# A change to a kernel

A Trainium2 kernel in raw Bass. Each change is traced through the code before it is run; then its result is given, and at the end why.

## The inputs

From the reference program:

~~~python
kernel_name = 'mk_sandwich_d1_jaxref_r4_866f90'
~~~

The reference program's inputs, by name, type and shape:

~~~text
L0_attn_hidden_states: float32 [8, 512, 512]
L0_attn_q_w: float32 [512, 512]
L0_attn_q_b: float32 [512]
L0_attn_k_w: float32 [32, 512]
L0_attn_k_b: float32 [32]
L0_attn_v_w: float32 [32, 512]
L0_attn_v_b: float32 [32]
L0_attn_o_w: float32 [512, 512]
L0_attn_o_b: float32 [512]
L0_ffn_router_weight: float32 [8, 512]
L0_ffn_gate_up_proj: float32 [8, 704, 512]
L0_ffn_down_proj: float32 [8, 512, 352]
L0_ffn_sh_gate_w: float32 [1408, 512]
L0_ffn_sh_up_w: float32 [1408, 512]
L0_ffn_sh_down_w: float32 [512, 1408]
L0_ffn_shared_gate_w: float32 [1, 512]
~~~

## The kernel

This version passes the check below. Parts that the changes do not touch are left out, as marked.

~~~python
import concourse.bass as bass
from concourse import mybir
from contextlib import ExitStack
F32 = mybir.dt.float32
F32R = mybir.dt.float32r
BF16 = mybir.dt.bfloat16
I32 = mybir.dt.int32
U32 = mybir.dt.uint32
ALU = mybir.AluOpType
ACT = mybir.ActivationFunctionType
AX_X = mybir.AxisListType.X
P = 128
S = 512
NB = 8
D = 512
C = D // P
QT = S // P
H = 16
HD = D // H
# ... lines 20 to 27 left out
TS = 512
# ... lines 29 to 32 left out
PLACE_COLUMN = [sum(PLACE_BLOCKS[:p]) for p in range(len(PLACE_WIDTH) + 1)]
# ... lines 34 to 36 left out
PLACE_OF = [*range(LOOPED), FULL, 8, FULL + 6, 9, FULL + 5, 10, FULL + 4, 11, FULL + 3, 12, FULL + 2, 13, FULL + 1, 14, 15]
# ... lines 38 to 57 left out
        self.engine, self.sem, self.n = engine, sem, 0
# ... lines 59 to 62 left out
class InverseStd:
    STEPS = 4 * NEWTON + 1
# ... lines 65 to 99 left out
    def refine(self, n):
        zero, three_halves = self.constants[:, 0, :], self.constants[:, 1, :]
        a, b, y = self.t[:, 0, :], self.t[:, 1, :], self.t[:, 2, :]
        at = self.STEPS * n
        self.nc.gpsimd.wait_ge(self.guessed, n + 1)
        def step(out, in0, in1, op):
            nonlocal at
            at += 1
            self.nc.gpsimd.tensor_tensor(out, in0, in1, op).then_inc(self.newton, 1)
            self.nc.gpsimd.wait_ge(self.newton, at)
# ... lines 110 to 117 left out
def build_attention(nc, x, wq, wvk, wo, wr, qb, vkb, ob, x1_out, xn_out, xnT_out, logits, idf, idb, mask, norm_constants):
    ctx = ExitStack()
    with ctx:
# ... lines 121 to 136 left out
        xn2 = sb("xn2", [P, QT, D])
# ... lines 138 to 142 left out
        Qs = sb("Qs", [QK + 1, H, S], F32R)
        KsS = sb("KsS", [QK, S], F32R)
        KsT = sb("KsT", [QK + 1, S], F32R)
        V = sb("V", [P, QT, HD])
        ones_f = sb("ones_f", [P, QT, HD])
# ... lines 148 to 157 left out
        bank = [ctx.enter_context(nc.psum_tensor(f"at_bank{i}", [P, 512], F32)) for i in range(8)]
        S_ps, T_ps = bank[0:3], bank[4:7]
        AV_ps, F_ps = bank[3], bank[7]
        xn2_moved = sem("xn2_moved")
        w_in, w_hi, w_split = [sem("w_in0"), sem("w_in1"), xn2_moved, sem("w_in3")], sem("w_hi"), sem("w_split")
        WEIGHTS = [(x_res[:, :, 0:2 * HD], wvk_s, wvk), (y[:], wq_s, wq), (xn2[:], wo_s, wo),
                   (x_res[:, :, 2 * HD:2 * HD + R], wr_s, wr)]
        b_in = sem("b_in")
        x_in_s, x_res_s = sem("x_in_s"), sem("x_res_s")
        q_moved = [sem(f"q_moved{c}") for c in range(C)]
        q_spilled = [sem(f"q_spilled{c}") for c in range(C)]
        kS_moved, kT_moved = sem("kS_moved"), sem("kT_moved")
        row_moved = [sem(f"row_moved{r}") for r in range(2)]
        q_dram = nc.dram_tensor("q_dram", (2, C, P, S), F32, kind="Internal").ap()
        x1_stored, xnT_stored = sem("x1_stored"), sem("xnT_stored")
        scores, rows_ps, shifted = sem("scores"), sem("rows_ps"), sem("shifted")
        summed, mixed, projected = sem("summed"), sem("mixed"), sem("projected")
        xT1_ps, qkv_ps, v_ps, xT2_ps = sem("xT1_ps"), sem("qkv_ps"), sem("v_ps"), sem("xT2_ps")
        rt_ps, lg_ps = sem("rt_ps"), sem("lg_ps")
        vk_scaled, vk_high, max_ready = sem("vk_scaled"), sem("vk_high"), sem("max_ready")
        sums_taken, inverted, spread, mixed_taken = sem("sums_taken"), sem("inverted"), sem("spread"), sem("mixed_taken")
        xT1_lo, xT2_lo, qkv_lo, v_ready, y_ready, lg_ready = (sem("xT1_lo"), sem("xT2_lo"), sem("qkv_lo"),
                                                              sem("v_ready"), sem("y_ready"), sem("lg_ready"))
        pt_ready, row_taken, OT_hi = sem("pt_ready"), sem("row_taken"), sem("OT_hi")
        xT1_hi, xT2_hi, qkv_hi, lgT_ready = sem("xT1_hi"), sem("xT2_hi"), sem("qkv_hi"), sem("lgT_ready")
        x_normed, y_normed, xn_ready = sem("x_normed"), sem("y_normed"), sem("xn_ready")
        pt_masked, OT_lo, x1_ready, made = sem("pt_masked"), sem("OT_lo"), sem("x1_ready"), sem("made")
        S_UNITS = [((2, 0), (0, (QT - 1) * P)), ((3, 0),), ((1, 0),)]
        T_UNITS = [((0, 0),), ((3, 0), (1, P)), ((2, 0),)]
        TOFF = [0, (QT + 1) * P, 2 * QT * P, QT * P]
        TFROM = [0, QT * P, 2 * QT * P]
        TW = [QT * P, QT * P, 2 * P]
# ... lines 190 to 196 stand in the diff
            return not isinstance(n, int) or 0 <= n < NB
        def group(b, s, steps):
            n = b if s >= HG + 1 else b - 1
            return (n, steps[s]) if s in steps and has(n) else (None, None)
        block = ctx.enter_context(nc.Block())
        def turns(engine, turn):
            turn(0)
            turn(1)
            with engine.Fori(2, NB - 2) as b:
                turn(b)
            for b in range(NB - 2, NB + 2):
                turn(b)
        def seq(dram, b):
            return dram[bass.ds(b, 1)].rearrange("o p t d -> p (o t) d")
        @block.sync
        def _(sp):
            sp.dma_start(x_in[:], seq(x, 0)).then_inc(x_in_s, 16)
            for part, (staged, _, dram) in enumerate(WEIGHTS[0:2]):
                sp.dma_start(staged, dram).then_inc(w_in[part], 16)
            sp.dma_start(qb_s[:], qb).then_inc(b_in, 16)
            sp.dma_start(vkb_s[:], vkb).then_inc(b_in, 16)
            sp.dma_start(ob_s[:], ob.partition_broadcast(P)).then_inc(b_in, 16)
            for part, (staged, _, dram) in enumerate(WEIGHTS[2:4]):
                sp.dma_start(staged, dram).then_inc(w_in[2 + part], 16)
            def spill_q(n, c):
                sp.wait_ge(qkv_lo, 5 * n + 2 + c)
                for half in range(2):
                    sp.dma_start(q_dram[half, c], q_h[c % 2][half][:].bitcast(F32)).then_inc(q_spilled[c], 16)
            def move_k(n, Ks, moved):
                for at, half in ((0, 0), (1, 0), (2, 1)):
                    sp.dma_start(Ks[HD * at:HD * at + HD, :].bitcast(F32),
                                  vk_h[half][HD:2 * HD, :].bitcast(F32)).then_inc(moved, 16)
            def move_q(n, c):
                if has(n - 1):
                    sp.wait_ge(shifted, 3 * (H * (n - 1) + HG * (c + 1)))
                sp.wait_ge(q_spilled[c], 32 * n + 32)
                for at, half in ((0, 0), (1, 1), (2, 0)):
                    sp.dma_start(Qs[HD * at:HD * at + HD, HG * c:HG * (c + 1), :].bitcast(F32),
# ... lines 235 to 237 left out
            sp.wait_ge(qkv_lo, 1)
            move_k(0, KsS, kS_moved)
            move_k(0, KsT, kT_moved)
            spill_q(0, 0)
            spill_q(0, 1)
            move_q(0, 0)
            move_q(0, 1)
            sp.wait_ge(w_split, 6)
            def move_row(b, s):
                n, h = head(b, s, 1)
                if has(n):
                    sp.wait_ge(row_taken, H * n + h + 1)
                    sp.dma_start(Qs[QK:QK + 1, h, :].bitcast(F32),
                                 row[:, h % 2, :].bitcast(F32)).then_inc(row_moved[h % 2], 16)
            def turn(b):
                for s in range(H):
                    if s == H - 1 and has(b + 1):
                        sp.wait_ge(scores, 3 * H * (b + 1))
                        move_k(b + 1, KsS, kS_moved)
                    move_row(b, s)
                    if s == 0 and has(b):
                        spill_q(b, 2)
                    if s == 1 and has(b):
                        move_q(b, 2)
                        spill_q(b, 3)
                    if s == 2 and has(b):
                        if has(b - 1):
# ... lines 265 to 271 stand in the diff
                                         xT[half][:].bitcast(F32)).then_inc(xnT_stored, 16)
                        sp.dma_start(seq(xn_out, b - 2), xn2[:]).then_inc(xn2_moved, 16)
                    if s == 6 and has(b - 1):
                        if has(b - 2):
                            sp.wait_ge(x1_ready, QT * (b - 1))
                        sp.dma_start(x_res[:], seq(x, b - 1)).then_inc(x_res_s, 16)
                    if s == 11 and has(b + 2):
                        sp.wait_ge(xT1_ps, C * (b + 2))
                        sp.dma_start(x_in[:], seq(x, b + 2)).then_inc(x_in_s, 16)
                    if s == 13 and has(b + 1):
                        spill_q(b + 1, 0)
                    if s == 14:
                        if has(b + 1):
                            move_q(b + 1, 0)
                            spill_q(b + 1, 1)
                        if has(b - 1):
                            sp.wait_ge(x1_ready, QT * b)
                            sp.dma_start(seq(x1_out, b - 1), y[:]).then_inc(x1_stored, 16)
                    if s == 15 and has(b + 1):
                        move_q(b + 1, 1)
            turns(sp, turn)
            sp.wait_ge(x1_stored, 16 * NB)
            sp.wait_ge(xnT_stored, 32 * NB)
            sp.wait_ge(xn2_moved, 16 * NB + 16)
        @block.tensor
        def _(pe):
# ... lines 298 to 313 left out
            def transpose_maxima(n, h):
                pe.wait_ge(max_ready, 3 * (H * n + h) + 3)
                nc.tensor.transpose(AV_ps[0:QT, 0:P], nmax[:, h % 2, :], idf[:]).then_inc(rows_ps, 1)
            def query_scores(b, s):
# ... lines 318 to 321 left out
                n, h = head(b, s, 1)
                for units in ((0,), (1, 2)):
                    for u in units:
                        if has(n):
                            pe.wait_ge(max_ready, 3 * (H * n + h) + u + 1)
# ... lines 327 to 334 left out
            def key_scores(n, h, before):
                if h == 0:
                    pe.wait_ge(kT_moved, 48 * n + 48)
                pe.wait_ge(row_moved[h % 2], 8 * H * n + 16 * (h // 2) + 16)
                for tb, tiles in enumerate(T_UNITS):
                    if has(before[0]):
                        pe.wait_ge(pt_ready, 3 * (H * before[0] + before[1]) + tb + 1)
                    for j, col in tiles:
                        w = (QT - j) * P
                        last = nc.tensor.matmul(T_ps[tb][:, col:col + w], KsT[:, j * P:(j + 1) * P], Qs[:, h, j * P:S],
                                                start=((j, col) == tiles[0]), stop=((j, col) == tiles[-1]))
                    last.then_inc(shifted, 1)
            def over_keys(weights, g, tiles):
                for j in tiles:
                    for k in range(HG):
                        last = nc.tensor.matmul(AV_ps[HD * k:HD * k + HD, j * P:S], weights[:, j, :],
                                                PT[g % 2][:, k, TOFF[j]:TOFF[j] + (QT - j) * P],
                                                start=(j == 0), stop=(j == QT - 1), tile_position=(0, HD * k))
                return last
            def begin_values(b, s):
                n, g = group(b, s, SUM_STEP)
                if g is not None:
                    pe.wait_ge(pt_masked, H * n + HG * (g + 1))
                    if g > 0:
                        pe.wait_ge(mixed_taken, C * n + g)
                    elif has(n - 1):
# ... lines 361 to 381 stand in the diff
                    if has(b):
                        pe.wait_ge(qkv_lo, 5 * b + 5)
                else:
                    pe.wait_ge(xT2_lo, C * n + c)
                transpose_x(xn2, c, F_ps, xT2_ps)
            def x_to_columns(n, c):
                if c == 0:
                    pe.wait_ge(x_normed, QT * n + QT)
                    pe.wait_ge(v_ready, n)
                    if has(n - 2):
                        pe.wait_ge(y_ready, QT * (n - 1))
                else:
                    pe.wait_ge(xT1_lo, C * n + c)
                transpose_x(x_in, c, F_ps, xT1_ps)
            def first_filler(b, s):
                if s in Q_STEP:
                    n = b if s == 0 else b + 1
# ... lines 399 to 414 stand in the diff
                    last.then_inc(lg_ps, 1)
                if 5 <= s < 5 + QT and has(b - 1):
                    i = s - 5
                    if i > 0:
                        pe.wait_ge(y_ready, QT * (b - 1) + i)
# ... lines 420 to 426 stand in the diff
                            last = nc.tensor.matmul(F_ps[:], OT[j][:, c, i * P:(i + 1) * P], wo_s[k][:, c, :],
                                                    start=(c == 0 and n == 0), stop=(c == C - 1 and n == 2))
                    last.then_inc(projected, 1)
                if s in (9, 10) and has(b + 1):
                    x_to_columns(b + 1, 2 * s - 18)
                if s == 11 and has(b + 1):
# ... lines 433 to 446 stand in the diff
                                                idf[0:HD, 0:HD], start=True, stop=True)
                    last.then_inc(v_ps, 1)
            pe.wait_ge(made, 3)
            pe.wait_ge(x_normed, QT)
            for c in range(C):
                transpose_x(x_in, c, bank[4 + c], xT1_ps)
            pe.wait_ge(xT1_lo, C)
            pe.wait_ge(w_split, 3)
            project_vk(bank[0])
            pe.wait_ge(w_split, 4)
            for c in range(C - 1):
# ... lines 458 to 485 stand in the diff
        def _(dve):
            def low_x(n, c, ps, hi_sem, lo_sem):
                dve.wait_ge(hi_sem, C * n + c + 1)
                nc.vector.tensor_tensor(xT[1][:, c, :], ps[:], xT[0][:, c, :].bitcast(F32),
                                        ALU.subtract).then_inc(lo_sem, 1)
            def low_vk(n):
                dve.wait_ge(qkv_hi, 5 * n + 1)
                if has(n - 1):
                    dve.wait_ge(kS_moved, 48 * n)
                    dve.wait_ge(kT_moved, 48 * n)
                nc.vector.tensor_copy(vk_h[0][:], vk[:]).then_inc(vk_high, 1)
                dve.wait_ge(vk_high, n + 1)
                nc.vector.tensor_tensor(vk_h[1][:], vk[:], vk_h[0][:].bitcast(F32),
                                        ALU.subtract).then_inc(qkv_lo, 1)
            def low_q(n, c, ps):
                dve.wait_ge(qkv_hi, 5 * n + c + 2)
                nc.vector.scalar_tensor_tensor(out=q_h[c % 2][1][:], in0=ps[:], scalar=qb_s[:, c:c + 1],
                                               in1=q_h[c % 2][0][:].bitcast(F32), op0=ALU.add,
                                               op1=ALU.subtract).then_inc(qkv_lo, 1)
            dve.wait_ge(x_in_s, 16)
            for i in range(QT):
                norm[0].row_stats(x_in, i)
            norm[0].await_stats(0)
            norm[0].aggregate()
# ... lines 510 to 516 left out
            dve.wait_ge(w_split, 1)
            nc.vector.tensor_tensor(vkbs_s[:], vkb_s[:], vks_s[:], ALU.mult).then_inc(w_split, 1)
            def low_weights(part):
                staged, halves, _ = WEIGHTS[part]
                dve.wait_ge(w_hi, part + 1)
                nc.vector.tensor_tensor(halves[1][:], staged, halves[0][:].bitcast(F32), ALU.subtract).then_inc(w_split, 1)
            low_weights(0)
            low_weights(1)
            for c in range(C):
                low_x(0, c, bank[4 + c], xT1_hi, xT1_lo)
            low_weights(2)
            low_weights(3)
            low_vk(0)
            for c in range(C - 1):
                low_q(0, c, bank[1 + c])
            def maximum(b, s, u):
                if not has(b):
                    return
                dve.wait_ge(scores, 3 * (H * b + s) + u + 1)
                for i, col in S_UNITS[u]:
                    last = nc.vector.tensor_reduce(nmax[:, s % 2, i:i + 1], S_ps[u][:, col:col + (i + 1) * P],
                                                   AX_X, ALU.max, negate=True)
                last.then_inc(max_ready, 1)
            def first_low(b, s):
                if s in Q_STEP:
# ... lines 542 to 550 stand in the diff
                if 5 <= s < 5 + QT and has(b - 1):
                    i = s - 5
                    if i == 0 and has(b - 2):
                        dve.wait_ge(x1_stored, 16 * (b - 1))
                        dve.wait_ge(xn_ready, QT * (b - 1))
                    dve.wait_ge(projected, QT * (b - 1) + i + 1)
                    nc.vector.tensor_tensor(y[:, i, :], F_ps[:], ob_s[:], ALU.add).then_inc(y_ready, 1)
                if s in (9, 10) and has(b + 1):
                    low_x(b + 1, 2 * s - 18, F_ps, xT1_hi, xT1_lo)
# ... lines 560 to 567 stand in the diff
                if s == 4 and has(b):
                    dve.wait_ge(v_ps, b + 1)
                    nc.vector.tensor_copy(V[:], F_ps[:, 0:QT * HD].rearrange("p (t d) -> p t d", t=QT)).then_inc(v_ready, 1)
            def take_sums(b, s):
                n, g = group(b, s, SUM_STEP)
                if g is not None:
                    dve.wait_ge(summed, C * n + g + 1)
                    nc.vector.transpose(sums_T[:], AV_ps[:]).then_inc(sums_taken, 1)
            def invert_sums(b, s):
                n, g = group(b, s - 1, SUM_STEP)
                if g is not None:
                    dve.wait_ge(sums_taken, C * n + g + 1)
                    nc.vector.reciprocal(over_T[:], sums_T[:].rearrange("p (t q) -> p t q", q=HD)[:, :, 0]
                                         ).then_inc(inverted, 1)
            def spread_inverses(b, s):
                n, g = group(b, s - 1, SUM_STEP)
                if g is not None:
                    dve.wait_ge(inverted, C * n + g + 1)
                    nc.vector.transpose(over_sum[:].rearrange("p (t q) -> p t q", q=HD),
                                        over_T[:].unsqueeze(2).to_broadcast([P, S // HD, HD])).then_inc(spread, 1)
            def scale_mixed(b, s):
                n, g = group(b, s, MIX_STEP)
                if g is not None:
                    dve.wait_ge(mixed, C * n + g + 1)
# ... lines 592 to 594 left out
                    elif has(n - 1):
                        dve.wait_ge(OT_lo, C * n)
                    nc.vector.tensor_tensor(mixed_f[:], AV_ps[:], over_sum[:], ALU.mult).then_inc(mixed_taken, 1)
            def norm_steps(b, s, at):
                x_, projection, x1_ = norm
                if has(b + 1):
                    if 1 <= s < 1 + QT and at == 3:
                        dve.wait_ge(x_in_s, 16 * (b + 2))
                        x_.row_stats(x_in, s - 1)
                    if (s, at) == (5, 0):
                        x_.await_stats(b + 1)
                    if (s, at) == (5, 1):
                        x_.aggregate()
                    if (s, at) == (5, 2):
                        x_.halve(b + 1)
                    if (s, at) == (5, 3):
                        x_.shift_bits(b + 1)
                    if (s, at) == (6, 0):
                        x_.guess(b + 1)
                if has(b - 1):
                    if 6 <= s < 6 + QT and at == 0:
                        dve.wait_ge(y_ready, QT * (b - 1) + s - 5)
                        projection.row_stats(y, s - 6)
                    if (s, at) == (9, 1):
                        projection.await_stats(b - 1)
                    if (s, at) == (9, 2):
                        projection.aggregate()
                    if (s, at) == (9, 3):
                        projection.halve(b - 1)
                    if (s, at) == (10, 0):
# ... lines 625 to 643 stand in the diff
                    maximum(b, s, 0)
                    norm_steps(b, s, 0)
                    invert_sums(b, s)
# ... lines 647 to 653 stand in the diff
                        second_low(b, s)
                    else:
                        maximum(b, s, 2)
                        norm_steps(b, s, 2)
                        first_low(b, s)
                    take_sums(b, s)
                    scale_mixed(b, s)
                    take_v(b, s)
                    norm_steps(b, s, 3)
            turns(dve, turn)
        @block.scalar
        def _(act):
            def normalize(dst, src, k, n, i, done):
                act.wait_ge(norm[k].ready, n + 1)
                nc.scalar.activation(dst[:, i, :], src[:, i, :], ACT.Identity, bias=norm[k].bias[:, i:i + 1],
                                     scale=norm[k].rstd[:, i:i + 1]).then_inc(done, 1)
            def high_x(n, c, ps, ps_sem, hi_sem):
                act.wait_ge(ps_sem, C * n + c + 1)
                nc.scalar.activation(xT[0][:, c, :], ps[:], ACT.Copy).then_inc(hi_sem, 1)
            def scale_vk(n, ps):
                act.wait_ge(qkv_ps, 5 * n + 1)
                nc.scalar.activation(vk[:], ps[0:2 * HD, :], ACT.Identity, bias=vkbs_s[:],
                                     scale=vks_s[:]).then_inc(qkv_hi, 1)
            def high_q(n, c, ps):
# ... lines 678 to 680 left out
                elif has(n - 1):
# ... lines 682 to 689 left out
            for i in range(QT):
                normalize(x_in, x_in, 0, 0, i, x_normed)
            for c in range(C):
                high_x(0, c, bank[4 + c], xT1_ps, xT1_hi)
# ... lines 694 to 700 left out
            def exponentials(b, s, tb):
                n, h = head(b, s, 3)
                if not has(n):
                    return
                g = h // HG
                act.wait_ge(shifted, 3 * (H * n + h) + tb + 1)
                if h % HG == 0 and tb == 0:
                    if g >= 2:
                        act.wait_ge(mixed, C * n + g - 1)
                    elif has(n - 1):
                        act.wait_ge(mixed, C * n + g - 1)
                nc.scalar.activation(PT[g % 2][:, h % HG, TFROM[tb]:TFROM[tb] + TW[tb]],
                                     T_ps[tb][:, 0:TW[tb]], ACT.Exp).then_inc(pt_ready, 1)
            def take_row(b, s):
                n, h = head(b, s, 1)
                if has(n):
                    act.wait_ge(rows_ps, H * n + h + 1)
                    if h >= 2:
                        act.wait_ge(row_moved[h % 2], 8 * H * n + 16 * (h // 2))
                    elif has(n - 1):
                        act.wait_ge(row_moved[h % 2], 8 * H * n)
                    nc.scalar.activation(row[:, h % 2, :], AV_ps[0:QT, 0:P], ACT.Copy).then_inc(row_taken, 1)
            def first_high(b, s):
                if s in Q_STEP:
# ... lines 725 to 735 stand in the diff
                    if s == 9 and has(b - 2):
                        act.wait_ge(xnT_stored, 32 * (b - 1))
                    high_x(b + 1, 2 * s - 18, F_ps, xT1_ps, xT1_hi)
# ... lines 739 to 746 stand in the diff
                n, g = group(b, s - 1, MIX_STEP)
                if g is not None:
                    act.wait_ge(mixed_taken, C * n + g + 1)
                    if g == 0 and has(n - 1):
                        act.wait_ge(projected, QT * n)
                    nc.scalar.activation(OT[0][:, g, :], mixed_f[:], ACT.Copy).then_inc(OT_hi, 1)
            def turn(b):
                for s in range(H):
                    exponentials(b, s, 0)
                    take_row(b, s)
                    high_mixed(b, s)
                    exponentials(b, s, 1)
                    if s in PAIRED:
                        first_high(b, s)
                        exponentials(b, s, 2)
                        second_high(b, s)
                    else:
                        exponentials(b, s, 2)
                        first_high(b, s)
                    if s in (7, 8) and has(b + 1):
                        for i in range(2 * s - 14, 2 * s - 12):
                            normalize(x_in, x_in, 0, b + 1, i, x_normed)
# ... lines 769 to 780 stand in the diff
        def _(pool):
            nc.gpsimd.memset(norm_constants[:, 0, :], 0.0)
            nc.gpsimd.memset(norm_constants[:, 1, :], 1.5)
            nc.gpsimd.memset(idf[:], 0.0)
            nc.gpsimd.memset(ones_f[:], 1.0)
            nc.gpsimd.memset(mask_f[:], 0.0).then_inc(made, 1)
            pool.wait_ge(made, 1)
            nc.gpsimd.affine_select(out=idf[:], in_=idf[:], compare_op=ALU.not_equal, fill=1.0, base=0,
                                    pattern=[[-1, P]], channel_multiplier=1)
            nc.gpsimd.affine_select(out=mask_f[:], in_=mask_f[:], compare_op=ALU.is_ge, fill=MASKED, base=0,
                                    pattern=[[-1, P]], channel_multiplier=1).then_inc(made, 1)
            pool.wait_ge(made, 2)
            for k in range(2):
                nc.gpsimd.tensor_copy(idb[:, k, :], idf[:])
                last = nc.gpsimd.tensor_copy(mask[:, k, :], mask_f[:])
            last.then_inc(made, 1)
            norm[0].refine(0)
            def mask_later_keys(b, s):
                n, h = head(b, s, 3)
                if not has(n):
                    return
                pt = PT[h // HG % 2][:, h % HG, :]
                diagonals = pt.rearrange("p (t q) -> p t q", q=P)[:, 0:2 * QT + 1:QT, :]
                exps = 3 * (H * n + h) + 3
# ... lines 805 to 809 left out
                nc.gpsimd.affine_select(out=pt[:, TOFF[1]:TOFF[1] + P], in_=pt[:, TOFF[1]:TOFF[1] + P],
                                        compare_op=ALU.is_ge, fill=0.0, base=0, pattern=[[1, P]],
                                        channel_multiplier=-1).then_inc(pt_masked, 1)
            def low_mixed(b, s):
                n, g = group(b, s - 1, MIX_STEP)
                if g is not None:
                    pool.wait_ge(OT_hi, C * n + g + 1)
                    nc.gpsimd.tensor_tensor(OT[1][:, g, :], mixed_f[:], OT[0][:, g, :].bitcast(F32),
                                            ALU.subtract).then_inc(OT_lo, 1)
            def add_residual(n, i):
                pool.wait_ge(x_res_s, 16 * n + 16)
                pool.wait_ge(y_normed, QT * n + i + 1)
                nc.gpsimd.tensor_tensor(y[:, i, :], y[:, i, :], x_res[:, i, :], ALU.add).then_inc(x1_ready, 1)
            def turn(b):
                for s in range(H):
                    if s == 6 and has(b + 1):
                        norm[0].refine(b + 1)
                    if s == 10 and has(b - 1):
                        norm[1].refine(b - 1)
                    if s == 12 and has(b - 1):
                        add_residual(b - 1, 2)
                        add_residual(b - 1, 3)
                    low_mixed(b, s)
                    mask_later_keys(b, s)
# ... lines 834 to 840 stand in the diff
    ctx = ExitStack()
    with ctx:
        def sb(name, shape, dt=F32):
            return ctx.enter_context(nc.sbuf_tensor("ro_" + name, shape, dt, align_bytes=line_of(shape, dt)))
        def sem(name):
            return ctx.enter_context(nc.semaphore("ro_" + name))
        first_place = sb("first_place", [P, E])
        expert_no = sb("expert_no", [P, E])
        place_no = sb("place_no", [P, NT])
        place_base = sb("place_base", [P, NT])
        tile_place = sb("tile_place", [P, NT])
        lane_no = sb("lane_no", [P, P])
        column_no = sb("column_no", [P, SC])
        token_no = sb("token_no", [P, NTT])
        before = sb("before", [P, P], BF16)
        ones = sb("ones", [P, P], BF16)
        top = sb("top", [P, 4, NTT])
        inv = sb("inv", [P, NTT])
        prob = sb("prob", [P, NTT, E])
        t1 = sb("t1", [P, NTT, E])
        t2 = sb("t2", [P, NTT, E])
        pick = [sb(f"pick{k}", [P, NTT, E]) for k in range(2)]
        picked = sb("picked", [P, NTT, E], BF16)
        count = [sb(f"count{k}", [P, NTT, E]) for k in range(2)]
# ... lines 865 to 1042 left out
class GatedProducts:
# ... lines 1044 to 1059 left out
    def down(self, n, c, weights, tiles=QT, tiles_before=None):
        pe, m = self.pe, self.rows[c]
        if c == 0:
            pe.wait_ge(self.s["out_taken"], QT * n if tiles_before is None else tiles_before)
# ... lines 1064 to 1077 left out
def high_x(nc, n, c, xT, gate_up_ps, s, w=TS):
    nc.scalar.wait_ge(s["xT_done"], C * n + c + 1)
    nc.scalar.activation(xT[0][:, c, 0:w], gate_up_ps[1 - c // 2][c % 2][:, 0:w], ACT.Copy).then_inc(s["xT_hi"], 1)
def low_x(nc, n, c, xT, gate_up_ps, s, w=TS):
    nc.vector.wait_ge(s["xT_hi"], C * n + c + 1)
    nc.vector.tensor_tensor(xT[1][:, c, 0:w], gate_up_ps[1 - c // 2][c % 2][:, 0:w], xT[0][:, c, 0:w].bitcast(F32),
                            ALU.subtract).then_inc(s["xT_lo"], 1)
# ... lines 1085 to 1089 left out
def gate_times_up(nc, n, c, rows, silu, act, gate_up_ps, s, w=TS, tiles_before=None):
# ... lines 1091 to 1097 left out
    else:
        nc.vector.wait_ge(s["out_done"], QT * n if tiles_before is None else tiles_before)
# ... lines 1100 to 1105 left out
class ExpertWeights:
# ... lines 1107 to 1129 left out
    def piece(self, q, r, j=None):
        which, k = self.PIECES[q]
        t = self.whole[r][which] if j is None else (self.gu_s, self.dn_s)[which][r][j]
# ... lines 1133 to 1162 left out
def build_experts(nc, xn, weights, ys, token_of_slot, stored, stage, idf):
    ctx = ExitStack()
    with ctx:
# ... lines 1166 to 1176 left out
        bank = [ctx.enter_context(nc.psum_tensor(f"ex_bank{i}", [P, 512], F32)) for i in range(8)]
# ... lines 1178 to 1191 left out
        def _(sp):
            def store(n):
                sp.wait_ge(s["out_taken"], blocks_before(n) + blocks(n))
                if isinstance(n, int):
                    at = PLACE_COLUMN[PLACE_OF[n]]
                    sp.dma_start(ys[:, at:at + BLOCKS[n], :], y_out[:, 0:BLOCKS[n], :]).then_inc(stored, 16)
                else:
                    sp.dma_start(ys[:, bass.ds(QT * n, QT), :], y_out[:]).then_inc(stored, 16)
            def turn(n, r, pair):
# ... lines 1201 to 1203 left out
                elif n == NT - 1:
# ... lines 1205 to 1269 left out
        def _(act):
            for c in range(C):
                high_x(nc, 0, c, xT, gate_up_ps, s)
            def turn(n, r, pair):
# ... lines 1274 to 1284 left out
                if not last:
                    for c in range(C):
                        high_x(nc, n + 1, c, xT, gate_up_ps, s, ahead)
# ... lines 1288 to 1293 left out
        def _(dve):
            for q in range(WN):
                weights.split_lo(0, 0, q)
            for c in range(C):
                low_x(nc, 0, c, xT, gate_up_ps, s)
            def turn(n, r, pair):
# ... lines 1300 to 1308 left out
                if not last:
                    for c in range(C):
                        low_x(nc, n + 1, c, xT, gate_up_ps, s, ahead)
            turns(dve, turn)
def build_shared(nc, stage, ys, ys_stored, x1, out, gate, weight, slot, idf, norm_constants):
    ctx = ExitStack()
    with ctx:
# ... lines 1316 to 1331 left out
        bank = [ctx.enter_context(nc.psum_tensor(f"sh_bank{i}", [P, 512], F32)) for i in range(8)]
# ... lines 1333 to 1387 left out
        def _(act):
# ... lines 1389 to 1397 left out
            def normalize(b):
                for i in range(QT):
                    act.wait_ge(norm.ready, b + 1)
                    nc.scalar.activation(f[:, i, :], f[:, i, :], ACT.Identity, bias=norm.bias[:, i:i + 1],
                                         scale=norm.rstd[:, i:i + 1]).then_inc(normed, 1)
            def turn(b, last, begun=0):
                for c in range(begun, NC):
                    gate_silu(nc, b, c, rows, silu, gate_up_ps, s)
                    if c == 6 and begun == 0:
                        normalize(b - 1)
# ... lines 1408 to 1417 left out
            normalize(NB - 1)
# ... lines 1419 to 1540 left out
~~~

## The check

Each version is built for the chip and then run in the instruction-level simulator with its race detector on. The run must end, and the outputs must be finite and agree with the reference within bounds. A version can fail by a data race, a semaphore race, a deadlock, NaN or inf, wrong values, a read of memory that it has not written, or a refusal by the build. The simulator fills memory that was never written with NaN and refuses most reads of bytes that still belong to an earlier tile.

## Change 1, to the kernel above

~~~diff
--- before.py
+++ after.py
@@ -190,7 +190,7 @@
         SUM_STEP = {9: 0, 13: 1, 1: 2, 3: 3}
         MIX_STEP = {10: 0, 14: 1, 2: 2, 4: 3}
         Q_STEP = {12: 0, 13: 1, 15: 2, 0: 3}
-        PAIRED = (1, 2, 9, 10)
+        PAIRED = (2, 3, 9, 10)
         def head(b, s, lag):
             return (b, s - lag) if s >= lag else (b - 1, s - lag + H)
         def has(n):
@@ -265,7 +265,7 @@
                             sp.wait_ge(shifted, 3 * H * b)
                             move_k(b, KsT, kT_moved)
                         move_q(b, 3)
-                    if s == 3 and has(b - 2):
+                    if s == 4 and has(b - 2):
                         sp.wait_ge(xT2_lo, C * (b - 1))
                         for half in range(2):
                             sp.dma_start(xnT_out[bass.ds(b - 2, 1), half].rearrange("o p c t -> p (o c) t"),
@@ -361,21 +361,21 @@
                         pe.wait_ge(mixed_taken, C * n)
                     if has(head(b, s, 1)[0]):
                         pe.wait_ge(row_taken, H * head(b, s, 1)[0] + head(b, s, 1)[1] + 1)
-                    over_keys(ones_f, g, range(2))
+                    over_keys(ones_f, g, range(3))
                 n, g = group(b, s, MIX_STEP)
                 if g is not None:
                     pe.wait_ge(v_ready, n + 1)
                     pe.wait_ge(sums_taken, C * n + g + 1)
                     if has(head(b, s, 1)[0]):
                         pe.wait_ge(row_taken, H * head(b, s, 1)[0] + head(b, s, 1)[1] + 1)
-                    over_keys(V, g, range(2))
+                    over_keys(V, g, range(3))
             def end_values(b, s):
                 n, g = group(b, s, SUM_STEP)
                 if g is not None:
-                    over_keys(ones_f, g, range(2, QT)).then_inc(summed, 1)
+                    over_keys(ones_f, g, range(3, QT)).then_inc(summed, 1)
                 n, g = group(b, s, MIX_STEP)
                 if g is not None:
-                    over_keys(V, g, range(2, QT)).then_inc(mixed, 1)
+                    over_keys(V, g, range(3, QT)).then_inc(mixed, 1)
             def normed_to_columns(n, b, c):
                 if c == 0:
                     pe.wait_ge(xn_ready, QT * n + QT)
@@ -399,16 +399,20 @@
                     if has(n):
                         if s == 12:
                             pe.wait_ge(qkv_hi, 5 * n + 1)
+                        elif s == 15 and has(b - 2):
+                            pe.wait_ge(lg_ready, b - 1)
                         else:
                             pe.wait_ge(qkv_lo, 5 * n + 1 + Q_STEP[s])
                         project_q(Q_STEP[s], F_ps)
-                if s in (1, 2) and has(b - 2):
-                    normed_to_columns(b - 2, b, 2 * s - 2)
-                if s == 3 and has(b - 2):
+                if s in (2, 3) and has(b - 2):
+                    normed_to_columns(b - 2, b, 2 * s - 4)
+                if s == 4 and has(b - 2):
                     pe.wait_ge(xT2_lo, C * (b - 1))
                     split_product(F_ps[0:R, :], wr_s, slice(0, R)).then_inc(rt_ps, 1)
-                if s == 4 and has(b - 2):
+                if s == 14 and has(b - 2):
                     pe.wait_ge(lgT_ready, b - 1)
+                    if has(b + 1):
+                        pe.wait_ge(qkv_lo, 5 * b + 8)
                     for t in range(QT):
                         last = nc.tensor.matmul(F_ps[:, t * R:(t + 1) * R], lgT[:, t * P:(t + 1) * P],
                                                 idf[0:R, 0:R], start=True, stop=True)
@@ -420,7 +424,7 @@
                     elif has(b):
                         pe.wait_ge(v_ready, b + 1)
                     elif has(b - 2):
-                        pe.wait_ge(lg_ready, b - 1)
+                        pe.wait_ge(lgT_ready, b - 1)
                     for c in range(C):
                         pe.wait_ge(OT_lo, C * (b - 1) + c + 1)
                         for n, (j, k) in enumerate(PASSES):
@@ -433,14 +437,14 @@
                     pe.wait_ge(xT1_lo, C * (b + 2))
                     project_vk(F_ps)
             def second_filler(b, s):
-                if s in (1, 2) and has(b - 2):
-                    normed_to_columns(b - 2, b, 2 * s - 1)
+                if s in (2, 3) and has(b - 2):
+                    normed_to_columns(b - 2, b, 2 * s - 3)
                 if s in (9, 10) and has(b + 1):
                     x_to_columns(b + 1, 2 * s - 17)
             def transpose_v(b, s):
                 if s == 4 and has(b):
                     if has(b - 2):
-                        pe.wait_ge(lg_ready, b - 1)
+                        pe.wait_ge(lgT_ready, b - 1)
                     pe.wait_ge(qkv_lo, 5 * b + 5)
                     for j in range(QT):
                         last = nc.tensor.matmul(F_ps[:, j * HD:(j + 1) * HD], vk[0:HD, j * P:(j + 1) * P],
@@ -458,28 +462,35 @@
                 project_q(c, bank[1 + c])
             pe.wait_ge(w_split, 6)
             pe.wait_ge(qkv_lo, 4)
+            def rows_of_maxima(b, s):
+                n, h = head(b, s, 1)
+                if has(n):
+                    m, g = group(b, s - 1, SUM_STEP)
+                    k, f = group(b, s - 1, MIX_STEP)
+                    if g is not None:
+                        pe.wait_ge(sums_taken, C * m + g + 1)
+                    elif f is not None:
+                        pe.wait_ge(mixed_taken, C * k + f + 1)
+                    elif has(head(b, s, 2)[0]):
+                        pe.wait_ge(row_taken, H * head(b, s, 2)[0] + head(b, s, 2)[1] + 1)
+                    transpose_maxima(n, h)
             def turn(b):
                 for s in range(H):
-                    n, h = head(b, s, 1)
-                    if has(n):
-                        m, g = group(b, s - 1, SUM_STEP)
-                        k, f = group(b, s - 1, MIX_STEP)
-                        if g is not None:
-                            pe.wait_ge(sums_taken, C * m + g + 1)
-                        elif f is not None:
-                            pe.wait_ge(mixed_taken, C * k + f + 1)
-                        elif has(head(b, s, 2)[0]):
-                            pe.wait_ge(row_taken, H * head(b, s, 2)[0] + head(b, s, 2)[1] + 1)
-                        transpose_maxima(n, h)
+                    if s == 0:
+                        first_filler(b, s)
                     if has(b):
                         query_scores(b, s)
-                    first_filler(b, s)
+                    rows_of_maxima(b, s)
+                    if s > 0:
+                        first_filler(b, s)
+                    n, h = head(b, s, 2)
+                    if s in (1, 14) and has(n):
+                        key_scores(n, h, head(b, s, 3))
                     begin_values(b, s)
                     second_filler(b, s)
                     end_values(b, s)
                     transpose_v(b, s)
-                    n, h = head(b, s, 2)
-                    if has(n):
+                    if s not in (1, 14) and has(n):
                         key_scores(n, h, head(b, s, 3))
             turns(pe, turn)
         @block.vector
@@ -542,9 +553,9 @@
                     n = b if s == 0 else b + 1
                     if has(n):
                         low_q(n, Q_STEP[s], F_ps)
-                if s in (1, 2) and has(b - 2):
-                    low_x(b - 2, 2 * s - 2, F_ps, xT2_hi, xT2_lo)
-                if s == 4 and has(b - 2):
+                if s in (2, 3) and has(b - 2):
+                    low_x(b - 2, 2 * s - 4, F_ps, xT2_hi, xT2_lo)
+                if s == 14 and has(b - 2):
                     dve.wait_ge(lg_ps, b - 1)
                     nc.vector.tensor_copy(logits[:, bass.ds(QT * (b - 2), QT), :],
                                           F_ps[:, 0:QT * R].rearrange("p (t r) -> p t r", t=QT)).then_inc(lg_ready, 1)
@@ -560,8 +571,8 @@
                 if s == 11 and has(b + 1):
                     low_vk(b + 1)
             def second_low(b, s):
-                if s in (1, 2) and has(b - 2):
-                    low_x(b - 2, 2 * s - 1, F_ps, xT2_hi, xT2_lo)
+                if s in (2, 3) and has(b - 2):
+                    low_x(b - 2, 2 * s - 3, F_ps, xT2_hi, xT2_lo)
                 if s in (9, 10) and has(b + 1):
                     low_x(b + 1, 2 * s - 17, F_ps, xT1_hi, xT1_lo)
             def take_v(b, s):
@@ -625,19 +636,19 @@
                         projection.shift_bits(b - 1)
                     if (s, at) == (10, 1):
                         projection.guess(b - 1)
-                    if s in (12, 13) and at < 2:
-                        i = 2 * (s - 12) + at
+                    if s in (12, 13) and at > 1:
+                        i = 2 * (s - 12) + at - 2
                         dve.wait_ge(x1_ready, QT * (b - 1) + i + 1)
                         x1_.row_stats(y, i)
-                    if (s, at) == (13, 2):
+                    if (s, at) == (14, 0):
                         x1_.await_stats(b - 1)
-                    if (s, at) == (13, 3):
+                    if (s, at) == (14, 1):
                         x1_.aggregate()
-                    if (s, at) == (14, 0):
+                    if (s, at) == (14, 2):
                         x1_.halve(b - 1)
-                    if (s, at) == (14, 1):
+                    if (s, at) == (14, 3):
                         x1_.shift_bits(b - 1)
-                    if (s, at) == (14, 2):
+                    if (s, at) == (15, 0):
                         x1_.guess(b - 1)
             def turn(b):
                 for s in range(H):
@@ -647,7 +658,7 @@
                     maximum(b, s, 1)
                     norm_steps(b, s, 1)
                     spread_inverses(b, s)
-                    if s in PAIRED:
+                    if s in PAIRED or s == 0:
                         first_low(b, s)
                         maximum(b, s, 2)
                         norm_steps(b, s, 2)
@@ -725,11 +736,11 @@
                     n = b if s == 0 else b + 1
                     if has(n):
                         high_q(n, Q_STEP[s], F_ps)
-                if s in (1, 2) and has(b - 2):
-                    if s == 1 and not has(b):
+                if s in (2, 3) and has(b - 2):
+                    if s == 2 and not has(b):
                         act.wait_ge(xnT_stored, 32 * (b - 2))
-                    high_x(b - 2, 2 * s - 2, F_ps, xT2_ps, xT2_hi)
-                if s == 3 and has(b - 2):
+                    high_x(b - 2, 2 * s - 4, F_ps, xT2_ps, xT2_hi)
+                if s == 4 and has(b - 2):
                     act.wait_ge(rt_ps, b - 1)
                     nc.scalar.activation(lgT[:], F_ps[0:R, :], ACT.Copy).then_inc(lgT_ready, 1)
                 if s in (9, 10) and has(b + 1):
@@ -739,8 +750,8 @@
                 if s == 11 and has(b + 1):
                     scale_vk(b + 1, F_ps)
             def second_high(b, s):
-                if s in (1, 2) and has(b - 2):
-                    high_x(b - 2, 2 * s - 1, F_ps, xT2_ps, xT2_hi)
+                if s in (2, 3) and has(b - 2):
+                    high_x(b - 2, 2 * s - 3, F_ps, xT2_ps, xT2_hi)
                 if s in (9, 10) and has(b + 1):
                     high_x(b + 1, 2 * s - 17, F_ps, xT1_ps, xT1_hi)
             def high_mixed(b, s):
@@ -769,12 +780,10 @@
                     if s in (10, 11) and has(b - 1):
                         for i in range(2 * s - 20, 2 * s - 18):
                             normalize(y, y, 1, b - 1, i, y_normed)
-                    if s == H - 1 and has(b - 1):
-                        act.wait_ge(xn2_moved, 16 * b)
-                        for i in range(2):
-                            normalize(xn2, y, 2, b - 1, i, xn_ready)
-                    if s == 0 and has(b - 2):
-                        for i in range(2, QT):
+                    if s in (0, 1) and has(b - 2):
+                        if s == 0:
+                            act.wait_ge(xn2_moved, 16 * (b - 1))
+                        for i in range(2 * s, 2 * s + 2):
                             normalize(xn2, y, 2, b - 2, i, xn_ready)
             turns(act, turn)
         @block.gpsimd
@@ -834,7 +843,7 @@
                     if s == 11 and has(b - 1):
                         add_residual(b - 1, 0)
                         add_residual(b - 1, 1)
-                    if s == 14 and has(b - 1):
+                    if s == 15 and has(b - 1):
                         norm[2].refine(b - 1)
             turns(pool, turn)
 def build_routing(nc, logits, gate, weight, slot, token_of_slot, tile_expert, weights):
~~~

### Trace

1. Hunks in order.
 - PAIRED becomes (2,3,9,10).
 - SP: xnT_out store moves from s=3 to s=4.
 - PE: over_keys splits 3+1 on AV_ps. The F_ps chain moves: project_q at s=15 waits lg_ready instead of qkv_lo, xn transposes go to s=2,3, the router product to s=4, and the logits transposes go from s=4 to s=14 with a guarded qkv_lo wait. The projection and transpose_v wait lgT_ready instead of lg_ready. rows_of_maxima follows query_scores, project_q leads at s=0, and key_scores goes earlier at s=1,14.
 - DVE: low_x(xT2) at s=2,3, logits copy at s=14, x1_ statistics later, first_low early at s=0.
 - ACT: high_x(xT2) at s=2,3, lgT copy at s=4, xn2 normalized at s=0,1 of the next turn.
 - Pool: refine(norm[2]) at s=15.

2. PAIRED and xT. PE c=0 goes at s=2 after `pe.wait_ge(xn_ready, QT * n + QT)` and, with has(b), qkv_lo 5b+5. In turn 3 that is 20, the last low_q of block 3, so both F_ps and xT are free of it. ACT, DVE and PE alternate c=0,1 at s=2 and c=2,3 at s=3. `2*s-4` and `2*s-3` give 0,1,2,3, so every column is covered.

3. SP store at s=4 waits xT2_lo C*(b-1). In turn 2 that is 4, block 0 complete. The next writer of xT is ACT at s=9, with xnT_stored 32*(b-1), or ACT at s=2 of a tail turn, with 32*(b-2). In turn 8 the latter is 192, which is blocks 0 to 5. Covered.

4. over_keys: begin has j=0,1,2 and end has j=3. start stays on j=0, stop on j=3, and `summed`/`mixed` sit on the last. Between them only second_filler runs, which writes F_ps. With the new PE order, the transposed maxima go to AV_ps after query_scores but before begin_values, and begin_values waits row_taken for the same head. At s=14, g=1 mixing: key_scores is placed between, on T_ps only. Nothing enters AV_ps in the gap.

5. Could the earlier key_scores deadlock? At s=14 it is head 12 and needs pt_ready of head 11. ACT issues head 11 at s=14; its shifted was given by PE at s=13, and its take_row needs rows_ps for head 13, already issued at s=14. At s=1 it is head 15 of the previous block against head 14. No cycle appears.

6. project_q at s=15, turn 2: lg_ready 1 comes from the DVE copy at s=14 of turn 2. The PE logits transposes before it waited `pe.wait_ge(qkv_lo, 5 * b + 8)` = 18, which is block 3's count after vk, c=0 and c=1 (16, 17, 18). That equals the replaced wait 5*3+1+2=18. In turns 0 and 1 the old branch applies. Turn 6 behaves the same. The removed wait is carried.

7. lgT: written by ACT at s=4 after rt_ps b-1 and read by PE at s=14 after lgT_ready b-1. The next write is in turn b+1, after rt_ps b, which PE issues after those reads. transpose_v and the projection at s=5 need only the ACT read of F_ps[0:R] finished, and lgT_ready says so.

8. x1_ statistics: Pool adds rows 0,1 at s=11 and 2,3 at s=12. DVE takes rows 0,1 at s=12 and 2,3 at s=13 (at=2,3), aggregates at (14,1) and guesses at (15,0). Pool refines at s=15. ACT normalizes xn2 at s=0,1 after `norm[k].ready`, with xn2_moved 16*(b-1): turn 2 needs 16, the initial weight load; turn 3 needs 32, block 0's store. y is overwritten at s=5 only after `dve.wait_ge(xn_ready, QT * (b - 1))`. Closed.

9. The logits transposes in F_ps at s=14: who read F_ps last, and does PE wait for that reader? For turns 2 to 6, has(b+1) holds, and qkv_lo 5b+8 covers DVE's low_q at s=13.

10. Turn 7: has(8) is false, so only lgT_ready 6 is waited. The last F_ps writer is the projection i=3 at s=8, read by DVE's `y[:, 3, :], F_ps[:], ob_s[:]` add. PE at s=9 to 14 takes max_ready of heads of block 7, which DVE issues after that add. VectorE is strict FIFO per the Trainium skill's TensorE page, so those increments follow the read. Ordered indirectly.

11. Turn 8: has(8) and has(9) are false, has(6) and has(7) true. At s=8 PE runs i=3: it waits y_ready 4*7+3=31, then OT_lo, writes F_ps and increments projected to 32. DVE waits projected 32, reads all of F_ps and raises y_ready to 32.

12. PE waits of turn 8 from s=9 on: query_scores is guarded by has(8), off. head(8,s,1) and head(8,s,2) are block 8, so there are no maxima or key scores. group gives n=8 for s≥HG+1, so there are no values. x_to_columns and project_vk need has(9) or more, off. Q_STEP has n=9, off. transpose_v is off. Then at s=14: `if s == 14 and has(b - 2): pe.wait_ge(lgT_ready, b - 1)` = 7, which ACT gave at s=4 and PE already needed at s=5. The qkv_lo wait is skipped.

13. Consequently PE's next instructions after the i=3 projection are four matmuls into `F_ps[:, t * R:(t + 1) * R]`, with nothing waiting for y_ready 32. DVE starts its read just when projected reaches 32. The same bytes of bank 7 are written by PE and read by DVE unordered; the Trainium skill's PSUM page calls two engines on one bank and quadrant at once a collision. Is there a back route? DVE's logits copy waits on lg_ps, which orders DVE after PE, not PE after the read. The race stands.

14. Previously the logits transposes stood at s=4, behind that turn's xn transposes and router product, whose chain starts with xn_ready. The move takes them behind the projection, whose final reader was unguarded in turn 8.

15. Turn 9: F_ps at s=2 follows turn 8's logits copy on DVE through the s=15 guess, Pool refine, ACT xn_ready 32. At s=14 the last reader is ACT's lgT copy, covered by lgT_ready 8. Clean.

16. Weighing: no deadlock was found, and counts up to turn 7 match. The missing order in turn 8 depends on no timing, since no wait exists there. Left-out lines lie outside the path: those in query_scores are under has(b), and the projection's printed i>0 branch waits only 31. The forecast is a data race on F_ps between PE's logits transposes for block 6 and DVE's y add for block 7, row tile 3.

Verdict before the run: it fails with a data race (chance of passing: 6 in 100).

### Result

The version failed with a data race.

~~~text
PsumBankConflict: PSUM bank conflict (core 0): DVE READ(at_bank7) and the earlier PE WRITE(at_bank7) both use PSUM bank 7, partitions 0-31, and nothing orders them: the earlier instruction is PE instruction #3808 and engine DVE is only synchronized with PE instructions through #3804.
Prior Instruction I-4269 :  PE Matmult out=[dt.float32@at_bank7_set+27:[[512, 128], [1, 9]]] in=[dt.float32@idf_set:[[128, 9], [1, 9]], dt.float32@at_lgT_set+384:[[512, 9], [1, 128]]] start_tensor_calc=True stop_tensor_calc=True tile_size=(32, 128) tile_position=(0, 0)  update:S[at_lg_ps]++1
Current Instruction I-5789 : DVE TensorTensor wait:S[at_projected]>=32 out=[dt.float32@at_y_set+1536:[[2048, 128], [1, 512]]] in=[dt.float32@at_bank7_set:[[512, 128], [1, 512]], dt.float32@at_ob_set:[[512, 128], [1, 512]]] op=AluOpType.add  update:S[at_y_ready]++1
~~~

## Trying a fix

Step 13 found it. PE #3808 is block 6's last transpose (offset 27 = 3 * R, `lg_ps`); DVE reads `at_bank7` behind `at_projected` >= 32, synchronized only through PE #3804. The skipped `qkv_lo` wait leaves the s=14 move without a reader's count: `y_ready` 32, or QT * b, is needed.

~~~diff
--- before.py
+++ after.py
@@ -414,4 +414,6 @@
                     if has(b + 1):
                         pe.wait_ge(qkv_lo, 5 * b + 8)
+                    elif has(b - 1):
+                        pe.wait_ge(y_ready, QT * b)
                     for t in range(QT):
                         last = nc.tensor.matmul(F_ps[:, t * R:(t + 1) * R], lgT[:, t * P:(t + 1) * P],
~~~

The new wait applies in turns 7 and 8, for `y_ready` 28 and 32. DVE raises each at s=8, before its s=14 logits copy, so no cycle with `lg_ps` arises, and no later increment can precede PE's next projection. Turn 9 keeps `lgT_ready` 8. Other printed F_ps handovers count correctly. The remaining risk is a second fault in the reordered AV_ps or norm steps that this race hid. Chance of passing: 88 in 100.

The patched version passed the check.

The pass bears out the cause and fits the forecast: `y_ready` 32 at turn 8 orders the logits transposes after DVE's read. The patched version was not run on a chip. This is a cure that gives up no part of the change. In turn 8 the logits transposes now start only after that add, as they must. In turn 7 the wait for 28 adds no order, since head 9's maxima already follow the add.

## Why change 1 failed

The deciding rule, in the Trainium skill's PSUM page, is that two engines on one bank and quadrant need an order. A wait on another engine's older count, such as `lgT_ready` 7, gives none against DVE's read.

Before the change the logits transposes stood at s = 4, ahead of the projection. The next PE write to bank 7 after the add was then a transpose behind `xn_ready`, which depends on that add.

That page says the chip does not arbitrate, raises an error and corrupts reads, so the same fault could spoil the result on a chip wherever the two accesses overlap; this was not run.

The trace in hindsight. Steps 11 to 13 decided it, and the message bears out step 13's answer that no back route exists: nothing orders the last transpose and DVE's read.

Step 10 is false in part: "PE at s=9 to 14 takes max_ready of heads of block 7, which DVE issues after that add". At s = 9 `rows_of_maxima` takes head 8, and at s = 8 DVE issues `maximum(b, s, 2)` before `first_low`, hence before the add. Among the maxima transposes the order begins with head 9, taken at s = 10; turn 7 is still ordered by s = 14.

The trace named no second fault, and the run of the patched version showed none.

To carry over. When a write to a PSUM bank is moved later past another user of that bank, recheck its guard in each tail turn: where `has(...)` turns a wait off, find the last reader of the bank and a wait that orders the write after that read, either on the reader's own semaphore or through a later instruction, as in turn 7.
